# A change to a kernel

A Trainium2 kernel in raw Bass. Each change is traced through the code before it is run; then its result is given, and at the end why.

## The inputs

From the reference program:

~~~python
kernel_name = 'mk_adaln_d2_jaxref_r8_ef5b47'
~~~

The reference program's inputs, by name, type and shape:

~~~text
L0_attn_x: float32 [4, 512, 128]
L0_attn_W_q: float32 [128, 128]
L0_attn_W_dkv: float32 [128, 32]
L0_attn_W_uk: float32 [32, 128]
L0_attn_W_uv: float32 [32, 128]
L0_attn_W_o: float32 [128, 128]
L0_attn_ln_gamma: float32 [32]
L0_attn_ln_beta: float32 [32]
L0_ffn_Wr: float32 [128, 8]
L0_ffn_br: float32 [8]
L0_ffn_W1: float32 [8, 128, 256]
L0_ffn_b1: float32 [8, 256]
L0_ffn_W2: float32 [8, 256, 128]
L0_ffn_b2: float32 [8, 128]
L0_c: float32 [4, 128]
L0_wmod: float32 [128, 768]
L1_attn_w_attn: float32 [384, 128]
L1_attn_b_attn: float32 [384]
L1_attn_la_attn: float32 [32, 128]
L1_attn_lb_attn: float32 [384, 32]
L1_attn_w_proj: float32 [128, 128]
L1_attn_b_proj: float32 [128]
L1_attn_la_proj: float32 [32, 128]
L1_attn_lb_proj: float32 [128, 32]
L1_ffn_Wr: float32 [128, 8]
L1_ffn_W1: float32 [8, 128, 512]
L1_ffn_b1: float32 [8, 512]
L1_ffn_W2: float32 [8, 512, 128]
L1_ffn_b2: float32 [8, 128]
L1_c: float32 [4, 128]
L1_wmod: float32 [128, 768]
~~~

## The kernel

This version passes the check below. Parts that the changes do not touch are left out, as marked.

~~~python
from contextlib import ExitStack
import numpy as np
import concourse.bass as bass
from concourse import mybir
ALU = mybir.AluOpType
ACT = mybir.ActivationFunctionType
AX = mybir.AxisListType.X
F32 = mybir.dt.float32
BF16 = mybir.dt.bfloat16
U32 = mybir.dt.uint32
LAYERS = 2
B, T, C = 4, 512, 128
P = 128
NI = T // P
NT = B * NI
NH, HD = 16, 8
GH = 4
NG = NH // GH
STEPS = B * NG
LAT = 32
RANK = 32
NE = 8
FC = (2, 4)
CAPACITY = int(T / NE * 1.25)
EPS = 1e-5
SCALE = 1.0 / float(np.sqrt(HD))
FAR = 1e4
MASKED = -1e30
VW = HD + 1
VROW = NH * VW + 32 - VW
Q_PARTS = (0, 1, 0, 1, 0, 2)
K_PARTS = (0, 1, 1, 0, 2, 0)
MAX_ROW = HD * len(Q_PARTS)
HALF = 64
P_SLOTS = 20
W_SLOTS = 4
ST_UNITS = 10
PAIR_UNITS = (((0, 0, 0),), ((0, 1, 0), (0, 3, 384)), ((1, 0, 0),), ((1, 1, 0), (1, 3, 384)),
              ((0, 2, 0), (1, 2, 256)))
def build(nc, a, out):
    with ExitStack() as ctx:
        def sb(name, shape, dt=F32):
            return ctx.enter_context(nc.sbuf_tensor(name, shape, dt))
        def sem(name):
            return ctx.enter_context(nc.semaphore(name))
# ... lines 46 to 49 left out
        ident = sb("ident", [P, P])
# ... lines 51 to 53 left out
        before = sb("before", [P, P], BF16)
# ... lines 55 to 58 left out
        cosT = sb("cosT", [P, T])
        sinT = sb("sinT", [P, T])
        cT = sb("cT", [P, LAYERS * B])
        silu = sb("silu", [P, 3, LAYERS * B])
        modT = sb("modT", [P, LAYERS, 6, B])
# ... lines 64 to 110 left out
        wmod = pw[:, 0:3, :].rearrange("p a (b n) -> p (a b n)", b=1).rearrange("p (l n) -> p l n", l=LAYERS)
        silu_bc = pw[:, 3:5, :].rearrange("p a (m n) -> p (a m) n", n=P)
# ... lines 113 to 137 left out
        NS = NE * CAPACITY
# ... lines 139 to 145 left out
        bank = [ctx.enter_context(nc.psum_tensor(f"bank{i}", [P, 512], F32)) for i in range(3)]
        pair = [ctx.enter_context(nc.psum_tensor(f"pair{i}", [P, 2, 512], F32)) for i in range(2)]
        pvb = ctx.enter_context(nc.psum_tensor("pvb", [P, 512], F32))
        scr_q = nc.dram_tensor("scr_q", (B, NH, HALF, T), BF16, kind="Internal").ap()
        scr_k = nc.dram_tensor("scr_k", (B, NH, HALF, T), BF16, kind="Internal").ap()
        scr_m = nc.dram_tensor("scr_m", (B, NG, 48, P), BF16, kind="Internal").ap()
        ld_x = [sem(f"ld_x{b}") for b in range(B)]
        ld_small, ld_mod, ld_attn, ld_moe = sem("ld_small"), sem("ld_mod"), sem("ld_attn"), sem("ld_moe")
        ld_latent = sem("ld_latent")
        ld_exp = [sem(f"ld_exp{k}") for k in range(W_SLOTS)]
        tails, pool_init = sem("tails"), sem("pool_init")
        act_silu, dve_silu, setup = sem("act_silu"), sem("dve_silu"), sem("setup")
        swapped, factors, updated = sem("swapped"), sem("factors"), sem("updated")
        pair_full = sem("pair_full")
        bank_full = sem("bank_full")
# ... lines 161 to 164 left out
        rotated, biased, split, v_ready = sem("rotated"), sem("biased"), [sem(f"split_{n}") for n in "qk"], sem("v_ready")
# ... lines 166 to 178 left out
        summed, stored = sem("summed"), sem("stored")
        REDUCTIONS = (1, 3, 4, 6, 7)
        SMALL = ["cT", "ident", "identb", "mask_q", "mask_k", "before", "ones", "tail_q", "tail_k", "cosT", "sinT",
                 "iota8", "iota_s"]
        smalls = dict(ident=ident, identb=identb, mask_q=mask_q, mask_k=mask_k, before=before, ones=ones,
                      tail_q=tail_q, tail_k=tail_k, cosT=cosT, sinT=sinT, cT=cT, iota8=iota8, iota_s=iota_s)
        n_mod = 16 * (2 + LAYERS)
        n_small = 16 * (len(SMALL) - 2)
        wq_in = a["L0_attn_W_q"]
        attn_loads = [
            (wq[:, 0, :], wq_in), (wuk[:, 0, :], a["L0_attn_W_uk"]), (wuv[:], a["L0_attn_W_uv"]),
            (wdkv[:], a["L0_attn_W_dkv"]), (lnlat[:], a["lnlat"]), (wqkv[:], a["w_attnT"]),
            (la_attn[:], a["L1_attn_la_attn"]), (lb_attn[:], a["lb_attnT"]), (la_proj[:], a["L1_attn_la_proj"]),
# ... lines 192 to 200 left out
        w1_1 = w1[:].rearrange("p (e n) -> p e n", e=W_SLOTS)
        w2_1 = w2[:].rearrange("p (e k n) -> p e k n", e=W_SLOTS, k=FC[1])
        block = ctx.enter_context(nc.Block())
        @block.sync
        def _(sp):
            xv = a["L0_attn_x"].rearrange("b (i p) c -> b p i c", p=P)
            for n in SMALL[:2]:
                sp.dma_start(smalls[n][:], a[n]).then_inc(ld_mod, 16)
            for L in range(LAYERS):
                sp.dma_start(wmod[:, L, :], a[f"L{L}_wmod"]).then_inc(ld_mod, 16)
            for b in range(B):
                sp.dma_start(x[:, b * NI:(b + 1) * NI, :], xv[b]).then_inc(ld_x[b], 16)
            for dst, src in attn_loads[:5]:
                sp.dma_start(dst, src).then_inc(ld_latent, 16)
            for n in SMALL[2:]:
                sp.dma_start(smalls[n][:], a[n]).then_inc(ld_small, 16)
            for dst, src in attn_loads[5:]:
                sp.dma_start(dst, src).then_inc(ld_attn, 16)
            sp.wait_ge(ld_small, n_small)
            for b in range(B):
                for tile_, scr in ((tail_q, scr_q), (tail_k, scr_k)):
                    for h0 in (0, NH // 2):
                        sp.dma_start(scr[b, h0:h0 + NH // 2, MAX_ROW:HALF, :], tile_[:]).then_inc(tails, 16)
            sp.dma_start(w1_0, a["L0_ffn_W1"].rearrange("e p n -> p e n")).then_inc(ld_moe, 16)
            for e in range(NE):
                sp.dma_start(w2_0[:, e], a["L0_ffn_W2"][e].rearrange("(k p) n -> p k n", p=P)).then_inc(ld_moe, 16)
            def load_expert(e):
                k = e % W_SLOTS
                if e >= W_SLOTS:
                    sp.wait_ge(y_split, 5 * (e - W_SLOTS + 1))
                sp.dma_start(w1_1[:, k, :], a["L1_ffn_W1"][e]).then_inc(ld_exp[k], 16)
                sp.dma_start(w2_1[:, k], a["L1_ffn_W2"][e].rearrange("(k p) n -> p k n", p=P))\
                  .then_inc(ld_exp[k], 16)
            def write_parts(L, b):
                for n, (scr, order_) in enumerate(((scr_q, Q_PARTS), (scr_k, K_PARTS))):
                    sp.wait_ge(split[n], 4 * (L * B + b + 1))
                    for r, part in enumerate(order_):
                        sp.dma_start(scr[b, :, r * HD:(r + 1) * HD, :], parts[:, n, part, :])\
                          .then_inc(scr_done[n][b], 16)
            def load_operands(L, b):
                sp.wait_ge(scr_done[0][b], 96 * (L + 1))
                sp.wait_ge(scr_done[1][b], 96 * (L + 1))
                for g in range(NG):
# ... lines 244 to 277 left out
        def _(pool):
            nc.gpsimd.memset(negh[:], -0.5).then_inc(pool_init, 1)
            nc.gpsimd.memset(kop[:, 0, :, :], 0.0).then_inc(pool_init, 1)
            nc.gpsimd.memset(kop[:, 1, :, :], 0.0).then_inc(pool_init, 1)
            nc.gpsimd.memset(vaug[:], 1.0).then_inc(pool_init, 1)
            nc.gpsimd.memset(onesf[:], 1.0).then_inc(pool_init, 1)
            pool.wait_ge(pool_init, 5)
            def stat(L, half, b):
                n = (2 * L + half) * B + b
                pool.wait_ge(ln_mv, NI * (n + 1))
                nc.gpsimd.tensor_scalar(ve[:, b, :], mv[:, b, :, 1], EPS, None, ALU.add).then_inc(ln_ve, 1)
                pool.wait_ge(ln_ve, n + 1)
                nc.gpsimd.tensor_tensor(rstd[:, b, :], ve[:, b, :], negh[:], ALU.pow).then_inc(ln_rstd, 1)
            def lat(b):
                pool.wait_ge(lat_mv, NI * (b + 1))
                nc.gpsimd.tensor_scalar(lve[:], lmv[:, :, 1], EPS, None, ALU.add).then_inc(lat_ve, 1)
                pool.wait_ge(lat_ve, b + 1)
                nc.gpsimd.tensor_tensor(lrstd[:], lve[:], negh[:], ALU.pow).then_inc(lat_rstd, 1)
            def max_turn(L, s):
                b, g = divmod(s, NG)
                gs = L * STEPS + s
                pool.wait_ge(m_copied, gs + 1)
                pool.dma_start(scr_m[b, g], mT[:, s % 2, :]).then_inc(m_out[g], 16)
                pool.wait_ge(m_out[g], 16 * (L * B + b + 1))
                src = scr_m[b, g].rearrange("(r part k) q -> r part k q", r=2, part=3)
                for par in range(2):
                    row = par * HALF + MAX_ROW
                    pool.dma_start(qop[row:row + 3, b % 2, 2 * g:2 * g + 2, :].rearrange("p j (i q) -> p (j i) q", i=NI),
                                   src[par]).then_inc(m_in[g], 16)
            work = dict(stat=stat, lat=lat, max_turn=max_turn)
            for name, *at in ORDER:
                if name in work:
                    work[name](*at)
        @block.scalar
        def _(act):
            nb = [0]
            def next_bank():
                nb[0] += 1
                act.wait_ge(bank_full, nb[0])
                return bank[(nb[0] - 1) % 3]
            def modulation():
                act.wait_ge(ld_mod, n_mod)
                nc.scalar.activation(silu[:, 0, :], cT[:], ACT.Exp, scale=-1.0).then_inc(act_silu, 1)
            def turn(L, half, b):
                src = next_bank()
                act.wait_ge(setup, 2)
                nc.scalar.activation(hT[:, b * T:(b + 1) * T], src[:], ACT.Identity,
                                     scale=modT[:, L, 3 * half + 1, b:b + 1],
                                     bias=modT[:, L, 3 * half, b:b + 1]).then_inc(h_ready, 1)
            def lat_turn(b):
                src = next_bank()
                act.wait_ge(ld_latent, n_latent)
                nc.scalar.activation(latT[:], src[0:LAT, :], ACT.Identity, scale=lnlat[:, 0:1],
                                     bias=lnlat[:, 1:2]).then_inc(latT_ready, 1)
            def bias_qk(b):
                for n in range(2):
                    src = next_bank()
                    act.wait_ge(split[n], 4 * (B + b))
                    nc.scalar.activation(full[:, n, :], src[:], ACT.Identity, bias=bqk[:, n:n + 1])\
                        .then_inc(biased, 1)
            def split_part(L, b, n, k):
# ... lines 339 to 341 left out
                if k == 0:
                    if L == 0:
                        act.wait_ge(rotated, 6 * b + 3 * n + 3)
                    else:
                        act.wait_ge(biased, 2 * b + n + 1)
                    if L * B + b:
                        act.wait_ge(scr_done[n][(b - 1) % B], 96 * (L + (b > 0)))
                    nc.scalar.activation(parts[:, n, 0, :], full[:, n, :], ACT.Copy).then_inc(split[n], 1)
                else:
                    act.wait_ge(split[n], base + 2)
                    nc.scalar.activation(parts[:, n, 1, :], rot[:, n, :], ACT.Copy).then_inc(split[n], 1)
            def scores_k(L, s, u):
                src = next_bank()
                gs = L * STEPS + s
                if u == 0 and gs >= 2:
                    act.wait_ge(pv_done, gs - 1)
                nc.scalar.activation(pw[:, (s % 2) * ST_UNITS + u, :], src[:], ACT.Exp, scale=SCALE)\
                    .then_inc(weights, 1)
            def max_turn(L, s):
                src = next_bank()
                gs = L * STEPS + s
                if gs >= 2:
                    gp = gs - 2
                    act.wait_ge(m_out[gp % NG], 16 * (gp // NG + 1))
                nc.scalar.activation(mT[:, s % 2, :], src[0:48, :].bitcast(BF16)[:, 0:P], ACT.Copy)\
                    .then_inc(m_copied, 1)
            def out_turn(L, b):
                src = next_bank()
                nc.scalar.activation(oT[:], src[:], ACT.Copy).then_inc(oT_ready, 1)
            def weigh_copy(L, s):
                gs = L * STEPS + s
                act.wait_ge(pv_done, gs + 1)
                if gs == 0:
                    act.wait_ge(factors, 4 * LAYERS)
                if gs >= 2:
                    act.wait_ge(o_step, 2 * (gs - 1))
                nc.scalar.activation(oT4[:, gs % 2, :], pvb[:], ACT.Copy).then_inc(pv_copied, 1)
            def route_exp(L, b):
                ts = slice(b * NI, (b + 1) * NI)
                act.wait_ge(exp_in, L * B + b + 1)
                if L == 0:
                    nc.scalar.activation(wk[:, 1, ts], wk[:, 0, ts], ACT.Exp).then_inc(exp_out, 1)
                else:
                    nc.scalar.activation(ex[:, ts, :], lgs[:, ts, :], ACT.Exp).then_inc(exp_out, 1)
            def hidden(n):
                if n == 0:
                    act.wait_ge(ld_attn, n_attn)
                b, e = divmod(n, NE)
                for f in range(FC[0]):
                    src = next_bank()
                    nc.scalar.activation(pw[:, (n % 3) * FC[0] + f, :], src[:], ACT.Relu,
                                         bias=b1[0][:, e, f:f + 1]).then_inc(hidden0, 1)
            def dispatch(b, k):
                src = next_bank()
                nc.scalar.activation(bufT[:, k * 4:(k + 1) * 4, b, :],
                                     src[:, 0:4 * CAPACITY].rearrange("p (e n) -> p e n", e=4), ACT.Identity,
                                     scale=modT[:, 1, 4, b:b + 1], bias=modT[:, 1, 3, b:b + 1])\
                    .then_inc(buf_ready, 1)
            def slots_turn(b, i):
                src = next_bank()
                nc.scalar.activation(slotsT[b][:, :, i * P:(i + 1) * P],
                                     src[0:CAPACITY, :].bitcast(BF16).rearrange("p (e n) -> p e n", e=NE),
                                     ACT.Copy).then_inc(slotsT_ready, 1)
            def expert_hidden(e):
                for f in range(FC[1]):
                    src = next_bank()
                    nc.scalar.activation(hid1[:, e % 2, f, :], src[:, 0:B * CAPACITY], ACT.Relu,
                                         bias=b1[1][:, e, f:f + 1]).then_inc(hidden1, 1)
            def expert_out(e):
                src = next_bank()
                nc.scalar.activation(oT4[:, e % 2, 0:B * CAPACITY], src[:, 0:B * CAPACITY], ACT.Identity,
                                     bias=b2_1[:, e:e + 1]).then_inc(yT_ready, 1)
            work = dict(modulation=modulation, turn=turn, lat_turn=lat_turn, scores_k=scores_k,
                        bias_qk=bias_qk, split_part=split_part, max_turn=max_turn, out_turn=out_turn, weigh_copy=weigh_copy, route_exp=route_exp, hidden=hidden, dispatch=dispatch,
                        slots_turn=slots_turn, expert_hidden=expert_hidden, expert_out=expert_out)
            for name, *at in ORDER:
                if name in work:
                    work[name](*at)
        @block.tensor
        def _(pe):
# ... lines 422 to 424 left out
            def next_pair(*reader):
                n = np_[0] % 2
                np_[0] += 1
                if pair_read[n]:
                    pe.wait_ge(*pair_read[n])
                pair_read[n] = reader
                return pair[n]
            def next_bank(*reader):
                n = nb[0] % 3
                nb[0] += 1
                if bank_read[n]:
                    pe.wait_ge(*bank_read[n])
                bank_read[n] = reader
                return bank[n]
            def modulation():
                pe.wait_ge(ld_mod, n_mod)
                pe.wait_ge(dve_silu, 4)
                u = next_pair(setup, 1)
                for L in range(LAYERS):
                    for j in range(6):
                        last = mm(u[:, 0, L * 24 + j * B:L * 24 + (j + 1) * B], wmod[:, L, j * C:(j + 1) * C],
                                  silu[:, 2, L * B:(L + 1) * B], start=True, stop=True)
                last.then_inc(pair_full, 1)
            def gate_factors(L):
                u = next_pair(factors, 4 * L + 4)
                gw = wmod[:, L, :].rearrange("p (j k c) -> p k j c", j=2, k=3)[:, 2]
                for b in range(B):
                    last = mm(u[:, b // 2, (b % 2) * 256:(b % 2 + 1) * 256], silu_bc[:, L * B + b, :], gw,
                              start=True, stop=True)
                last.then_inc(pair_full, 1)
            def low_rank():
                pe.wait_ge(ld_attn, n_attn)
                u = next_pair(updated, 2)
                mm(u[:, 0, 0:3 * C], la_attn[:], lb_attn[:], start=True, stop=True)
                mm(u[:, 1, 0:C], la_proj[:], lb_proj[:], start=True, stop=True).then_inc(pair_full, 1)
            def turn(L, half, b):
                n = (2 * L + half) * B + b
                if n == 0:
                    pe.wait_ge(ld_small, n_small)
                dst = next_bank(h_ready, n + 1)
                pe.wait_ge(ln_xn, NI * (n + 1))
                for i in range(NI):
                    last = nc.tensor.transpose(dst[:, i * P:(i + 1) * P], xn[:, b * NI + i, :], ident[:])
                last.then_inc(bank_full, 1)
            def lat(b):
                if b == 0:
                    pe.wait_ge(ld_latent, n_latent)
                    pe.wait_ge(swapped, 4)
                u = next_pair(lat_copied, b + 1)
# ... lines 474 to 478 left out
            def rotate_q(b):
                u = next_pair(rotated, 6 * b + 2)
                for v in range(2):
                    last = mm(u[:, v, :], wq[:, v, :], hT[:, b * T:(b + 1) * T], start=True, stop=True)
                last.then_inc(pair_full, 1)
            def lat_turn(b):
                dst = next_bank(latT_ready, b + 1)
                pe.wait_ge(latn_ready, NI * (b + 1))
                for i in range(NI):
                    last = nc.tensor.transpose(dst[0:LAT, i * P:(i + 1) * P], latn[:, i, :], ident[:])
                last.then_inc(bank_full, 1)
            def rotate_k(b):
                u = next_pair(rotated, 6 * b + 5)
                pe.wait_ge(latT_ready, b + 1)
                for v in range(2):
                    last = mm(u[:, v, :], wuk[:, v, :], latT[:], start=True, stop=True)
                last.then_inc(pair_full, 1)
            def bias_qk(b):
                if b == 0:
                    pe.wait_ge(updated, 2)
                pe.wait_ge(h_ready, 2 * B + b + 1)
                for v in range(2):
                    dst = next_bank(biased, 2 * b + v + 1)
                    mm(dst[:], wqkv[:, v * C:(v + 1) * C], hT[:, b * T:(b + 1) * T],
                       start=True, stop=True).then_inc(bank_full, 1)
            def values(L, b):
                u = next_pair(v_ready, NI * (L * B + b + 1))
# ... lines 506 to 509 left out
                    else:
                        last = mm(dst, hT[:, b * T + i * P:b * T + (i + 1) * P], wqkv[:, 2 * C:3 * C],
                                  start=True, stop=True)
                last.then_inc(pair_full, 1)
            def scores_q(L, s, k):
                b, g = divmod(s, NG)
                if k == 0:
                    pe.wait_ge(op_loaded[b % 2][g], 64 * (L * 2 + b // 2 + 1))
                u = next_pair(reduced, 7 * (L * STEPS + s) + REDUCTIONS[k])
                if k < 4:
                    pr, tiles = k // 2, ((3, 0),) if k % 2 == 0 else ((2, 0), (0, 384))
                    jobs = [(2 * pr + v, v, i, c0) for v in range(2) for i, c0 in tiles]
                else:
                    jobs = [(h, h // 2, 1, (h % 2) * 256) for h in range(GH)]
                for h, v, i, c0 in jobs:
                    head = g * GH + h
                    n = (i + 1) * P
                    mm(u[:, v, c0:c0 + n], qop[:, b % 2, head // 2, i * P:(i + 1) * P],
                       kop[:, b % 2, head, 0:n], start=True, stop=False)
                    last = mm(u[:, v, c0 + i * P:c0 + n], identb[:], mask_q[:], start=False, stop=True)
                last.then_inc(pair_full, 1)
            def max_turn(L, s):
                dst = next_bank(m_copied, L * STEPS + s + 1)
                pe.wait_ge(msplit, 4 * (L * STEPS + s + 1))
                tb = dst[0:48, :].bitcast(BF16)[:, 0:P]
                nc.tensor.transpose(tb, mparts[:, s % 2].rearrange("p a b c -> p (a b c)"), identb[:])\
                    .then_inc(bank_full, 1)
            def scores_k(L, s, k):
                b, g = divmod(s, NG)
                if k == 0:
# ... lines 540 to 569 left out
            def normalise(L, s):
                gs = L * STEPS + s
                u = next_pair(o_step, 2 * (gs + 1))
                pe.wait_ge(pv_copied, gs + 1)
                for i in range(NI):
                    last = nc.tensor.transpose(u[:, 0, i * P:(i + 1) * P], oT4[:, gs % 2, i * P:(i + 1) * P],
                                               ident[:])
                last.then_inc(pair_full, 1)
            def out_turn(L, b):
                dst = next_bank(oT_ready, L * B + b + 1)
                pe.wait_ge(o_step, 2 * (L * STEPS + (b + 1) * NG))
                for i in range(NI):
                    last = nc.tensor.transpose(dst[:, i * P:(i + 1) * P], o_nat[:, b % 2, i, :], ident[:])
                last.then_inc(bank_full, 1)
            def project(L, b):
                u = next_pair(gated, 2 * L * B + b + 1)
                pe.wait_ge(oT_ready, L * B + b + 1)
                for i in range(NI):
                    dst = u[:, 0, i * C:(i + 1) * C]
                    last = mm(dst, oT[:, i * P:(i + 1) * P], wo[:, L, :], start=True, stop=(L == 0))
                    if L == 1:
                        last = mm(dst, onesf[:], bproj[:], start=False, stop=True)
                last.then_inc(pair_full, 1)
            def logits(L, b):
                if L * B + b == 0:
                    pe.wait_ge(ld_attn, n_attn)
                u = next_pair(logits_read, L * B + b + 1)
                pe.wait_ge(h_ready, (2 * L + 1) * B + b + 1)
                for i in range(NI):
                    last = mm(u[:, 0, i * NE:(i + 1) * NE], hT[:, b * T + i * P:b * T + (i + 1) * P], wr[:, L, :],
                              start=True, stop=True)
                last.then_inc(pair_full, 1)
            def gate_turn(b):
                u = next_pair(gT_ready, b + 1)
                pe.wait_ge(gate_ready, b + 1)
                for i in range(NI):
                    last = nc.tensor.transpose(u[0:NE, 0, i * P:(i + 1) * P], gate[:, b * NI + i, :], ident[:])
                last.then_inc(pair_full, 1)
            def acc_start(b):
                u = next_pair(acc_started, b + 1)
                pe.wait_ge(gT_ready, b + 1)
                for i in range(NI):
                    last = mm(u[:, 0, i * C:(i + 1) * C], gT[:, i * P:(i + 1) * P], b2_0[:], start=True, stop=True)
                last.then_inc(pair_full, 1)
# ... lines 614 to 622 left out
            def hidden(n):
                if n == 0:
                    pe.wait_ge(ld_moe, 16 * (NE + 1))
                b, e = divmod(n, NE)
                for f in range(FC[0]):
                    dst = next_bank(hidden0, FC[0] * n + f + 1)
                    mm(dst[:], w1_0[:, e, f * P:(f + 1) * P], hT[:, b * T:(b + 1) * T],
                       start=True, stop=True).then_inc(bank_full, 1)
# ... lines 631 to 649 left out
            def slots_turn(b, i):
                dst = next_bank(slotsT_ready, NI * b + i + 1)
                tb = dst[0:CAPACITY, :].bitcast(BF16)
                for e in range(NE):
                    last = nc.tensor.transpose(tb[:, e * P:(e + 1) * P], slots[b % 2][:, i, e, :], identb[:])
                last.then_inc(bank_full, 1)
            def slot_weights(b):
                u = next_pair(slot_w_ready, b + 1)
                pe.wait_ge(gsplit, 4 * (b + 1))
                for e in range(NE):
                    for i in range(NI):
                        last = mm(u[0:CAPACITY, 0, 3 * e:3 * e + 3], slots[b % 2][:, i, e, :],
                                  gparts[:, b * NI + i, e, :], start=(i == 0), stop=(i == NI - 1))
                last.then_inc(pair_full, 1)
            def expert_hidden(e):
                pe.wait_ge(ld_exp[e % W_SLOTS], 32 * (e // W_SLOTS + 1))
                if e == 0:
                    pe.wait_ge(buf_ready, 2 * B)
                for f in range(FC[1]):
                    dst = next_bank(hidden1, FC[1] * e + f + 1)
                    mm(dst[:, 0:B * CAPACITY], w1_1[:, e % W_SLOTS, f * P:(f + 1) * P],
                       bufT[:, e].rearrange("p b n -> p (b n)"), start=True, stop=True).then_inc(bank_full, 1)
            def expert_out(e):
                dst = next_bank(yT_ready, e + 1)
                pe.wait_ge(hidden1, FC[1] * (e + 1))
                for f in range(FC[1]):
                    last = mm(dst[:, 0:B * CAPACITY], w2_1[:, e % W_SLOTS, f, :], hid1[:, e % 2, f, :],
                              start=(f == 0), stop=(f == FC[1] - 1))
                last.then_inc(bank_full, 1)
# ... lines 679 to 714 left out
        def _(v):
            V = nc.vector
            npair = [0]
            def next_pair():
                n = npair[0]
                npair[0] += 1
                v.wait_ge(pair_full, n + 1)
                return pair[n % 2]
            def tiles_of(b):
                return slice(b * NI, (b + 1) * NI)
            def modulation():
                v.wait_ge(act_silu, 1)
                V.tensor_scalar(silu[:, 1, :], silu[:, 0, :], 1.0, None, ALU.add).then_inc(dve_silu, 1)
                v.wait_ge(dve_silu, 1)
                V.reciprocal(silu[:, 0, :], silu[:, 1, :]).then_inc(dve_silu, 1)
                v.wait_ge(dve_silu, 2)
                V.tensor_tensor(silu[:, 2, :], cT[:], silu[:, 0, :], ALU.mult).then_inc(dve_silu, 1)
                v.wait_ge(dve_silu, 3)
                V.tensor_copy(silu_bc[:], silu[:, 2, :].unsqueeze(2).to_broadcast([P, LAYERS * B, P]))\
                    .then_inc(dve_silu, 1)
                u = next_pair()
                V.tensor_copy(modT[:], u[:, 0, 0:48].rearrange("p (l j b) -> p l j b", l=LAYERS, j=6))\
                    .then_inc(setup, 1)
                v.wait_ge(setup, 1)
                V.tensor_scalar(modT[:, :, 1::3, :], modT[:, :, 1::3, :], 1.0, None, ALU.add).then_inc(setup, 1)
            def swap_halves():
                v.wait_ge(ld_latent, n_latent)
                for w in (wq, wuk):
                    wv = w[:].rearrange("p v (h s k) -> p v h s k", s=2, k=HD // 2)
                    for s_ in range(2):
                        V.tensor_copy(wv[:, 1, :, s_, :], wv[:, 0, :, 1 - s_, :]).then_inc(swapped, 1)
            def gate_factors(L):
                u = next_pair()
                uv = u[:].rearrange("p a (b j c) -> p (a b) j c", b=2, j=2)
                if L:
                    v.wait_ge(factors, 4 * L)
                V.tensor_scalar(gsign, uv, 0.0, 2.0, ALU.is_ge, ALU.mult).then_inc(factors, 1)
                v.wait_ge(factors, 4 * L + 1)
                V.scalar_tensor_tensor(out=gabs, in0=gsign, scalar=-1.0, in1=uv,
                                       op0=ALU.add, op1=ALU.mult).then_inc(factors, 1)
                v.wait_ge(factors, 4 * L + 2)
                V.tensor_scalar(gabs, gabs, 0.25, None, ALU.max).then_inc(factors, 1)
                v.wait_ge(factors, 4 * L + 3)
                V.scalar_tensor_tensor(out=gates[:, L * B:(L + 1) * B], in0=gsign, scalar=-1.0,
                                       in1=gabs, op0=ALU.add, op1=ALU.mult).then_inc(factors, 1)
            def low_rank():
                u = next_pair()
                v.wait_ge(ld_attn, n_attn)
                V.scalar_tensor_tensor(out=wqkv[:], in0=u[:, 0, 0:3 * C], scalar=0.5, in1=wqkv[:],
                                       op0=ALU.mult, op1=ALU.add).then_inc(updated, 1)
                V.scalar_tensor_tensor(out=wo[:, 1, :], in0=u[:, 1, 0:C], scalar=0.5, in1=wo[:, 1, :],
                                       op0=ALU.mult, op1=ALU.add).then_inc(updated, 1)
            def stat(L, half, b):
                n = (2 * L + half) * B + b
                if n < B:
# ... lines 770 to 778 left out
            def norm(L, half, b):
                n = (2 * L + half) * B + b
                v.wait_ge(ln_mv, NI * (n + 1))
                v.wait_ge(ln_rstd, n + 1)
                for i in range(NI):
                    t = b * NI + i
                    V.tensor_scalar(xn[:, t, :], x[:, t, :], mv[:, b, i, 0:1], rstd[:, b, i:i + 1],
                                    ALU.subtract, ALU.mult).then_inc(ln_xn, 1)
# ... lines 787 to 798 left out
            def lat_norm(b):
                v.wait_ge(lat_mv, NI * (b + 1))
                v.wait_ge(lat_rstd, b + 1)
                if b:
                    v.wait_ge(latT_ready, b)
                for i in range(NI):
                    V.tensor_scalar(latn[:, i, :], latc[:, i, :], lmv[:, i, 0:1], lrstd[:, i:i + 1],
                                    ALU.subtract, ALU.mult).then_inc(latn_ready, 1)
            def split_part(L, b, n, k):
                if k % 2 == 0:
                    return
                base = 4 * (L * B + b)
                v.wait_ge(split[n], base + k)
                if k == 1:
                    V.tensor_tensor(rot[:, n, :], full[:, n, :], parts[:, n, 0, :], ALU.subtract).then_inc(split[n], 1)
# ... lines 814 to 816 left out
            def rotate(b, n):
                u = next_pair()
                done = 6 * b + 3 * n
                if b or n:
                    v.wait_ge(split[0], 4 * (b + n))
                if b:
                    v.wait_ge(split[1], 4 * b)
                V.tensor_tensor(rot[:, 0, :], u[:, 0, :], cosT[:], ALU.mult).then_inc(rotated, 1)
                V.tensor_tensor(rot[:, 1, :], u[:, 1, :], sinT[:], ALU.mult).then_inc(rotated, 1)
                v.wait_ge(rotated, done + 2)
                V.tensor_tensor(full[:, n, :], rot[:, 0, :], rot[:, 1, :], ALU.add).then_inc(rotated, 1)
            def rotate_q(b):
                rotate(b, 0)
            def rotate_k(b):
                rotate(b, 1)
            def values(L, b):
# ... lines 833 to 837 left out
                for i in range(NI):
                    if L == 0:
                        V.tensor_copy(dst[:, i], src[:, i]).then_inc(v_ready, 1)
                    else:
                        V.tensor_tensor(dst[:, i], src[:, i], bv[:].rearrange("p (h k) -> p h k", k=HD), ALU.add)\
                            .then_inc(v_ready, 1)
            def scores_q(L, s, k):
                u = next_pair()
                gs = L * STEPS + s
                nm = negmax[:, s % 2]
                if k == 0 and gs >= 2:
                    v.wait_ge(msplit, 4 * (gs - 1))
                pr = k // 2
                if k == 4:
                    V.tensor_reduce(nm[:, :, :, 1], u[:].rearrange("p j (r n) -> p r j n", r=2), AX, ALU.max,
                                    negate=True).then_inc(reduced, 1)
                    split_max(gs)
                elif k % 2 == 0:
                    V.tensor_reduce(nm[:, :, pr, 3], u[:], AX, ALU.max, negate=True).then_inc(reduced, 1)
                else:
                    V.tensor_reduce(nm[:, :, pr, 2], u[:, :, 0:384], AX, ALU.max, negate=True)\
                        .then_inc(reduced, 1)
                    V.tensor_reduce(nm[:, :, pr, 0], u[:, :, 384:512], AX, ALU.max, negate=True)\
                        .then_inc(reduced, 1)
# ... lines 862 to 883 left out
            def residual(src, L, half, b):
                n = (2 * L + half) * B + b + 1
                gb = gates[:, L * B + b, half, :].unsqueeze(1).to_broadcast([P, NI, C])
                if n == 1:
                    v.wait_ge(factors, 4 * LAYERS)
                else:
                    v.wait_ge(x_done, n - 1)
                V.tensor_tensor(upd[:], src, gb, ALU.mult).then_inc(gated, 1)
                v.wait_ge(gated, n)
                xb = x[:, tiles_of(b), :]
                V.tensor_tensor(xb, xb, upd[:], ALU.add).then_inc(x_done, 1)
            def project(L, b):
                residual(next_pair()[:, 0, :].rearrange("p (i c) -> p i c", i=NI), L, 0, b)
# ... lines 897 to 915 left out
            def r(ins):
                nroute[0] += 1
                ins.then_inc(route_step, 1)
                v.wait_ge(route_step, nroute[0])
            def bc(col):
                return col.unsqueeze(2).to_broadcast([P, NI, NE])
# ... lines 922 to 955 left out
            def gate_turn(b):
                u = next_pair()
                if b:
                    v.wait_ge(acc_started, b)
                V.tensor_copy(gT[:], u[0:NE, 0, :]).then_inc(gT_ready, 1)
            def acc_start(b):
                u = next_pair()
                V.tensor_copy(acc[:, tiles_of(b), :], u[:, 0, :].rearrange("p (t c) -> p t c", t=NI))\
                    .then_inc(acc_started, 1)
            def position(b):
                u = next_pair()
                v.wait_ge(chosen, 2 * (b + 1))
                V.tensor_tensor(pos[:, tiles_of(b)], u[:, 0, 0:NI * NE].rearrange("p (t e) -> p t e", e=NE),
                                away[:, tiles_of(b)], ALU.add).then_inc(pos_ready, 1)
# ... lines 970 to 982 left out
            def gate_residual(b):
                v.wait_ge(acc_step, NI * NE * (b + 1))
                residual(acc[:, tiles_of(b), :], 0, 1, b)
# ... lines 986 to 1025 left out
            def slot_weights(b):
                u = next_pair()
                V.tensor_reduce(slot_w[0:CAPACITY, :, b], u[0:CAPACITY, 0, 0:3 * NE].rearrange("p (e k) -> p e k", e=NE),
                                AX, ALU.add).then_inc(slot_w_ready, 1)
            def expert_turn(e):
                v.wait_ge(y_turned, e + 1)
# ... lines 1032 to 1046 left out
                V.tensor_copy(dst[:, 1, :], res).then_inc(y_split, 1)
                v.wait_ge(y_split, 5 * e + 4)
                V.tensor_tensor(dst[:, 2, :], res, dst[:, 1, :], ALU.subtract).then_inc(y_split, 1)
            def finish(b):
                v.wait_ge(summed, b + 1)
                residual(pair[b // 2][:, b % 2, :].rearrange("p (i c) -> p i c", i=NI), 1, 1, b)
            work = dict(modulation=modulation, swap_halves=swap_halves, gate_factors=gate_factors,
                        low_rank=low_rank, stat=stat, norm=norm, lat=lat, rotate_q=rotate_q, lat_norm=lat_norm,
                        rotate_k=rotate_k, split_part=split_part, values=values, scores_q=scores_q, normalise=normalise,
                        project=project, logits=logits, route=route,
                        gate_turn=gate_turn, acc_start=acc_start, position=position, outputs=outputs,
                        gate_residual=gate_residual, split_gates=split_gates, split_rows=split_rows,
                        fill_slots=fill_slots, slot_weights=slot_weights, expert_turn=expert_turn, finish=finish)
            for name, *at in ORDER:
                if name in work:
                    work[name](*at)
def with_extras(base, extras):
    out, k = [], 0
    for n, stage in enumerate(base):
        out.append(stage)
        upto = len(extras) * (n + 1) // len(base)
        out += extras[k:upto]
        k = upto
    return out
def norm_stages(L, half, b):
    return [("stat", L, half, b), ("norm", L, half, b), ("turn", L, half, b)]
def split_stages(L, b, n):
    return [("split_part", L, b, n, k) for k in range(4)]
def input_stages(L, b):
    if L == 0:
        return [("lat", b), ("rotate_q", b), ("lat_norm", b)] + split_stages(L, b, 0) + \
               [("lat_turn", b), ("rotate_k", b)] + split_stages(L, b, 1) + [("values", L, b)]
    queries, keys = split_stages(L, b, 0), split_stages(L, b, 1)
    return [("bias_qk", b)] + [stage for two in zip(queries, keys) for stage in two] + [("values", L, b)]
def routing_stages(L, b):
    out = norm_stages(L, 1, b) + [("logits", L, b), ("route_exp", L, b), ("route", L, b)]
    return out + ([("gate_turn", b), ("acc_start", b)] if L == 0 else [("position", b)])
def attention_step(L, s, extras):
    base = []
    later = {0: 0, 2: 1, 4: 2, 6: 3, 8: 4}
    for u in range(ST_UNITS):
        base.append(("scores_k", L, s, u))
        if u in later and s + NG < STEPS:
            base.append(("scores_q", L, s + NG, later[u]))
        if u == 3 and s + NG - 1 < STEPS:
            base.append(("max_turn", L, s + NG - 1))
        if s and u == 3:
            base.append(("weigh", L, s - 1))
        if s and u == 4:
            base.append(("weigh_copy", L, s - 1))
        if s and u == 7:
            base.append(("normalise", L, s - 1))
    return with_extras(base, extras)
def first_scores(L):
    out = []
    for s in range(NG):
        out += [("scores_q", L, s, k) for k in range(5)]
        if s:
            out.append(("max_turn", L, s - 1))
    return out
def attention_stages(L, more):
    out = []
    pending = []
    for s in range(STEPS):
        extras = list(more.get(s, []))
        b, r = divmod(s, NG)
        if b:
            done = routing_stages(L, b - 1)
            extras += {0: [], 1: [("out_turn", L, b - 1)], 2: [("project", L, b - 1)] + done[:1],
                       3: done[1:4]}[r]
        if r == 0 and b > 1:
            extras = routing_stages(L, b - 2)[4:] + extras
        out += attention_step(L, s, extras)
    return out
def tail_stages(L):
    last = routing_stages(L, B - 1)
    return ([("weigh", L, STEPS - 1), ("weigh_copy", L, STEPS - 1)],
            routing_stages(L, B - 2)[4:] + [("normalise", L, STEPS - 1), ("out_turn", L, B - 1),
                                            ("project", L, B - 1)] + last)
def order():
    out = [("modulation",)]
    n = [norm_stages(0, 0, b) for b in range(B)]
    out += n[0][:1] + n[1][:1] + n[0][1:] + [("swap_halves",)] + input_stages(0, 0) + n[1][1:] + n[2][:1] + input_stages(0, 1)
    out += with_extras(first_scores(0), n[3][:1] + n[2][1:] + n[3][1:] +
                        [("gate_factors", 0), ("gate_factors", 1), ("low_rank",)])
    out += attention_stages(0, {0: input_stages(0, 2)[:7], 1: input_stages(0, 2)[7:],
                                4: input_stages(0, 3)[:7], 5: input_stages(0, 3)[7:]})
    now, tail = tail_stages(0)
    out += now
    groups = []
    for b in range(B):
        for e in range(NE):
            nth = b * NE + e
            if nth == 0:
                groups.append([("hidden", 0)])
            groups.append(([("hidden", nth + 1)] if nth + 1 < B * NE else []) + [("outputs", nth)])
    flat = groups[0]
    g = groups[1:]
    later = [[("gate_residual", b)] + norm_stages(1, 0, b) + input_stages(1, b) for b in range(B)]
    flat += sum(with_extras(g[0:NE], [[t] for t in tail]), [])
    flat += sum(with_extras(g[NE:2 * NE], [[t] for t in later[0]]), [])
    first = first_scores(1)
    cut = len(first) // 2
    flat += sum(with_extras(g[2 * NE:3 * NE], [[t] for t in later[1] + first[:cut]]), [])
    flat += sum(with_extras(g[3 * NE:], [[t] for t in later[2] + first[cut:]]), [])
    out += flat
    out += attention_stages(1, {0: later[3][:5], 1: later[3][5:10], 2: later[3][10:]})
    now, tail = tail_stages(1)
    def dispatch(b):
        return [("split_gates", b), ("split_rows", b), ("fill_slots", b), ("dispatch", b, 0), ("dispatch", b, 1)] + \
               [("slots_turn", b, i) for i in range(NI)] + [("slot_weights", b)]
    out += with_extras(now + dispatch(0) + dispatch(1), tail[:-len(routing_stages(1, B - 1)) + 3])
    out += with_extras(dispatch(2), tail[-len(routing_stages(1, B - 1)) + 3:])
    out += dispatch(3)
    out += [("expert_hidden", 0), ("expert_out", 0), ("expert_hidden", 1)]
    for e in range(NE):
        out.append(("expert_turn", e))
        if e + 1 < NE:
            out.append(("expert_out", e + 1))
        if e + 2 < NE:
            out.append(("expert_hidden", e + 2))
        out.append(("combine", e))
    return out + [("finish", b) for b in range(B)]
ORDER = order()
def kernel(**inputs):
# ... lines 1172 to 1190 left out
    for L in range(LAYERS):
        arrays[f"b1_{L}"] = ins[f"L{L}_ffn_b1"].reshape(NE, FC[L], P).transpose(2, 0, 1)
    arrays["b2_1"] = ins["L1_ffn_b2"].T
    row, col = np.arange(P)[:, None], np.arange(P)[None, :]
# ... lines 1195 to 1204 left out
    half = HD // 2
# ... lines 1206 to 1208 left out
    arrays["cosT"] = np.tile(cos, (C // half, 1)).astype(f32)
    arrays["sinT"] = np.tile(np.concatenate([-sin, sin]), (NH, 1)).astype(f32)
    nc = bacc.Bacc("TRN2", target_bir_lowering=False, num_devices=1)
    arrays = {k: np.ascontiguousarray(x) for k, x in arrays.items()}
    aps = {k: nc.dram_tensor(f"in_{k}", x.shape, mybir.dt.from_np(x.dtype), kind="ExternalInput").ap()
           for k, x in arrays.items()}
    out = nc.dram_tensor("out_0", (B, T, C), F32, kind="ExternalOutput").ap()
# ... lines 1216 to 1219 left out
~~~

## The check

Each version is built for the chip and then run in the instruction-level simulator with its race detector on. The run must end, and the outputs must be finite and agree with the reference within bounds. A version can fail by a data race, a semaphore race, a deadlock, NaN or inf, wrong values, a read of memory that it has not written, or a refusal by the build. The simulator fills memory that was never written with NaN and refuses most reads of bytes that still belong to an earlier tile.

## Change 1, to the kernel above

~~~diff
--- before.py
+++ after.py
@@ -151,7 +151,7 @@
         scr_m = nc.dram_tensor("scr_m", (B, NG, 48, P), BF16, kind="Internal").ap()
         ld_x = [sem(f"ld_x{b}") for b in range(B)]
         ld_small, ld_mod, ld_attn, ld_moe = sem("ld_small"), sem("ld_mod"), sem("ld_attn"), sem("ld_moe")
-        ld_latent = sem("ld_latent")
+        ld_latent, ld_c, copied = sem("ld_latent"), sem("ld_c"), sem("copied")
         ld_exp = [sem(f"ld_exp{k}") for k in range(W_SLOTS)]
         tails, pool_init = sem("tails"), sem("pool_init")
         act_silu, dve_silu, setup = sem("act_silu"), sem("dve_silu"), sem("setup")
@@ -182,7 +182,9 @@
                  "iota8", "iota_s"]
         smalls = dict(ident=ident, identb=identb, mask_q=mask_q, mask_k=mask_k, before=before, ones=ones,
                       tail_q=tail_q, tail_k=tail_k, cosT=cosT, sinT=sinT, cT=cT, iota8=iota8, iota_s=iota_s)
-        n_mod = 16 * (2 + LAYERS)
+        n_mod = 16 * (1 + LAYERS)
+        FIRST_MOD = [(0, 0), (0, 1)]
+        OTHER_MOD = [(L, j) for L in range(LAYERS) for j in range(6) if (L, j) not in FIRST_MOD]
         n_small = 16 * (len(SMALL) - 2)
         wq_in = a["L0_attn_W_q"]
         attn_loads = [
@@ -204,11 +206,12 @@
         @block.sync
         def _(sp):
             xv = a["L0_attn_x"].rearrange("b (i p) c -> b p i c", p=P)
-            for n in SMALL[:2]:
-                sp.dma_start(smalls[n][:], a[n]).then_inc(ld_mod, 16)
+            sp.dma_start(cT[:], a["cT"]).then_inc(ld_c, 16)
+            sp.dma_start(x[:, 0:NI, :], xv[0]).then_inc(ld_x[0], 16)
+            sp.dma_start(ident[:], a["ident"]).then_inc(ld_mod, 16)
             for L in range(LAYERS):
                 sp.dma_start(wmod[:, L, :], a[f"L{L}_wmod"]).then_inc(ld_mod, 16)
-            for b in range(B):
+            for b in range(1, B):
                 sp.dma_start(x[:, b * NI:(b + 1) * NI, :], xv[b]).then_inc(ld_x[b], 16)
             for dst, src in attn_loads[:5]:
                 sp.dma_start(dst, src).then_inc(ld_latent, 16)
@@ -315,12 +318,15 @@
                 nb[0] += 1
                 act.wait_ge(bank_full, nb[0])
                 return bank[(nb[0] - 1) % 3]
-            def modulation():
-                act.wait_ge(ld_mod, n_mod)
+            def silus():
+                act.wait_ge(ld_c, 16)
                 nc.scalar.activation(silu[:, 0, :], cT[:], ACT.Exp, scale=-1.0).then_inc(act_silu, 1)
             def turn(L, half, b):
                 src = next_bank()
-                act.wait_ge(setup, 2)
+                if L == half == b == 0:
+                    act.wait_ge(setup, 1)
+                elif L == b == 0:
+                    act.wait_ge(setup, 3)
                 nc.scalar.activation(hT[:, b * T:(b + 1) * T], src[:], ACT.Identity,
                                      scale=modT[:, L, 3 * half + 1, b:b + 1],
                                      bias=modT[:, L, 3 * half, b:b + 1]).then_inc(h_ready, 1)
@@ -411,7 +417,7 @@
                 src = next_bank()
                 nc.scalar.activation(oT4[:, e % 2, 0:B * CAPACITY], src[:, 0:B * CAPACITY], ACT.Identity,
                                      bias=b2_1[:, e:e + 1]).then_inc(yT_ready, 1)
-            work = dict(modulation=modulation, turn=turn, lat_turn=lat_turn, scores_k=scores_k,
+            work = dict(silus=silus, turn=turn, lat_turn=lat_turn, scores_k=scores_k,
                         bias_qk=bias_qk, split_part=split_part, max_turn=max_turn, out_turn=out_turn, weigh_copy=weigh_copy, route_exp=route_exp, hidden=hidden, dispatch=dispatch,
                         slots_turn=slots_turn, expert_hidden=expert_hidden, expert_out=expert_out)
             for name, *at in ORDER:
@@ -436,17 +442,19 @@
                     pe.wait_ge(*bank_read[n])
                 bank_read[n] = reader
                 return bank[n]
-            def modulation():
-                pe.wait_ge(ld_mod, n_mod)
-                pe.wait_ge(dve_silu, 4)
-                u = next_pair(setup, 1)
-                for L in range(LAYERS):
-                    for j in range(6):
-                        last = mm(u[:, 0, L * 24 + j * B:L * 24 + (j + 1) * B], wmod[:, L, j * C:(j + 1) * C],
-                                  silu[:, 2, L * B:(L + 1) * B], start=True, stop=True)
+            def modulation(which):
+                if which == 0:
+                    pe.wait_ge(ld_mod, n_mod)
+                    pe.wait_ge(dve_silu, 3)
+                u = next_pair(setup, 2 * which + 1)
+                for L, j in FIRST_MOD if which == 0 else OTHER_MOD:
+                    col = (6 * L + j) * B
+                    last = mm(u[:, 0, col:col + B], wmod[:, L, j * C:(j + 1) * C], silu[:, 2, L * B:(L + 1) * B],
+                              start=True, stop=True)
                 last.then_inc(pair_full, 1)
             def gate_factors(L):
                 u = next_pair(factors, 4 * L + 4)
+                pe.wait_ge(dve_silu, 4)
                 gw = wmod[:, L, :].rearrange("p (j k c) -> p k j c", j=2, k=3)[:, 2]
                 for b in range(B):
                     last = mm(u[:, b // 2, (b % 2) * 256:(b % 2 + 1) * 256], silu_bc[:, L * B + b, :], gw,
@@ -459,8 +467,6 @@
                 mm(u[:, 1, 0:C], la_proj[:], lb_proj[:], start=True, stop=True).then_inc(pair_full, 1)
             def turn(L, half, b):
                 n = (2 * L + half) * B + b
-                if n == 0:
-                    pe.wait_ge(ld_small, n_small)
                 dst = next_bank(h_ready, n + 1)
                 pe.wait_ge(ln_xn, NI * (n + 1))
                 for i in range(NI):
@@ -513,6 +519,8 @@
                 last.then_inc(pair_full, 1)
             def scores_q(L, s, k):
                 b, g = divmod(s, NG)
+                if L == s == k == 0:
+                    pe.wait_ge(ld_small, n_small)
                 if k == 0:
                     pe.wait_ge(op_loaded[b % 2][g], 64 * (L * 2 + b // 2 + 1))
                 u = next_pair(reduced, 7 * (L * STEPS + s) + REDUCTIONS[k])
@@ -722,21 +730,28 @@
                 return pair[n % 2]
             def tiles_of(b):
                 return slice(b * NI, (b + 1) * NI)
-            def modulation():
+            def silus():
                 v.wait_ge(act_silu, 1)
                 V.tensor_scalar(silu[:, 1, :], silu[:, 0, :], 1.0, None, ALU.add).then_inc(dve_silu, 1)
                 v.wait_ge(dve_silu, 1)
                 V.reciprocal(silu[:, 0, :], silu[:, 1, :]).then_inc(dve_silu, 1)
                 v.wait_ge(dve_silu, 2)
                 V.tensor_tensor(silu[:, 2, :], cT[:], silu[:, 0, :], ALU.mult).then_inc(dve_silu, 1)
-                v.wait_ge(dve_silu, 3)
-                V.tensor_copy(silu_bc[:], silu[:, 2, :].unsqueeze(2).to_broadcast([P, LAYERS * B, P]))\
-                    .then_inc(dve_silu, 1)
-                u = next_pair()
-                V.tensor_copy(modT[:], u[:, 0, 0:48].rearrange("p (l j b) -> p l j b", l=LAYERS, j=6))\
-                    .then_inc(setup, 1)
-                v.wait_ge(setup, 1)
-                V.tensor_scalar(modT[:, :, 1::3, :], modT[:, :, 1::3, :], 1.0, None, ALU.add).then_inc(setup, 1)
+            def modulation(which):
+                u = next_pair()
+                for L, j0, j1 in ((0, 0, 2),) if which == 0 else ((0, 2, 6), (1, 0, 6)):
+                    V.tensor_copy(modT[:, L, j0:j1, :],
+                                  u[:, 0, (6 * L + j0) * B:(6 * L + j1) * B].rearrange("p (j b) -> p j b", b=B))\
+                        .then_inc(copied, 1)
+                if which == 0:
+                    v.wait_ge(copied, 1)
+                    V.tensor_scalar(modT[:, 0, 1, :], modT[:, 0, 1, :], 1.0, None, ALU.add).then_inc(setup, 1)
+                    V.tensor_copy(silu_bc[:], silu[:, 2, :].unsqueeze(2).to_broadcast([P, LAYERS * B, P]))\
+                        .then_inc(dve_silu, 1)
+                else:
+                    v.wait_ge(copied, 3)
+                    V.tensor_scalar(modT[:, 0, 4, :], modT[:, 0, 4, :], 1.0, None, ALU.add).then_inc(setup, 1)
+                    V.tensor_scalar(modT[:, 1, 1::3, :], modT[:, 1, 1::3, :], 1.0, None, ALU.add).then_inc(setup, 1)
             def swap_halves():
                 v.wait_ge(ld_latent, n_latent)
                 for w in (wq, wuk):
@@ -821,6 +836,8 @@
                     v.wait_ge(split[0], 4 * (b + n))
                 if b:
                     v.wait_ge(split[1], 4 * b)
+                if b == n == 0:
+                    v.wait_ge(ld_small, n_small)
                 V.tensor_tensor(rot[:, 0, :], u[:, 0, :], cosT[:], ALU.mult).then_inc(rotated, 1)
                 V.tensor_tensor(rot[:, 1, :], u[:, 1, :], sinT[:], ALU.mult).then_inc(rotated, 1)
                 v.wait_ge(rotated, done + 2)
@@ -1050,7 +1067,7 @@
             def finish(b):
                 v.wait_ge(summed, b + 1)
                 residual(pair[b // 2][:, b % 2, :].rearrange("p (i c) -> p i c", i=NI), 1, 1, b)
-            work = dict(modulation=modulation, swap_halves=swap_halves, gate_factors=gate_factors,
+            work = dict(silus=silus, modulation=modulation, swap_halves=swap_halves, gate_factors=gate_factors,
                         low_rank=low_rank, stat=stat, norm=norm, lat=lat, rotate_q=rotate_q, lat_norm=lat_norm,
                         rotate_k=rotate_k, split_part=split_part, values=values, scores_q=scores_q, normalise=normalise,
                         project=project, logits=logits, route=route,
@@ -1081,15 +1098,16 @@
 def routing_stages(L, b):
     out = norm_stages(L, 1, b) + [("logits", L, b), ("route_exp", L, b), ("route", L, b)]
     return out + ([("gate_turn", b), ("acc_start", b)] if L == 0 else [("position", b)])
+LEAD = 2
 def attention_step(L, s, extras):
     base = []
     later = {0: 0, 2: 1, 4: 2, 6: 3, 8: 4}
     for u in range(ST_UNITS):
         base.append(("scores_k", L, s, u))
-        if u in later and s + NG < STEPS:
-            base.append(("scores_q", L, s + NG, later[u]))
-        if u == 3 and s + NG - 1 < STEPS:
-            base.append(("max_turn", L, s + NG - 1))
+        if u in later and s + LEAD < STEPS:
+            base.append(("scores_q", L, s + LEAD, later[u]))
+        if u == 3 and s + LEAD - 1 < STEPS:
+            base.append(("max_turn", L, s + LEAD - 1))
         if s and u == 3:
             base.append(("weigh", L, s - 1))
         if s and u == 4:
@@ -1099,7 +1117,7 @@
     return with_extras(base, extras)
 def first_scores(L):
     out = []
-    for s in range(NG):
+    for s in range(LEAD):
         out += [("scores_q", L, s, k) for k in range(5)]
         if s:
             out.append(("max_turn", L, s - 1))
@@ -1124,9 +1142,10 @@
             routing_stages(L, B - 2)[4:] + [("normalise", L, STEPS - 1), ("out_turn", L, B - 1),
                                             ("project", L, B - 1)] + last)
 def order():
-    out = [("modulation",)]
     n = [norm_stages(0, 0, b) for b in range(B)]
-    out += n[0][:1] + n[1][:1] + n[0][1:] + [("swap_halves",)] + input_stages(0, 0) + n[1][1:] + n[2][:1] + input_stages(0, 1)
+    out = [("silus",)] + n[0][:1] + [("modulation", 0)] + n[0][1:] + [("swap_halves",)]
+    one, two = input_stages(0, 0), input_stages(0, 1)
+    out += one[:2] + n[1][:1] + [one[2]] + one[3:7] + n[1][1:] + one[7:9] + [("modulation", 1)] + one[9:] + two[:2] + n[2][:1] + two[2:]
     out += with_extras(first_scores(0), n[3][:1] + n[2][1:] + n[3][1:] +
                         [("gate_factors", 0), ("gate_factors", 1), ("low_rank",)])
     out += attention_stages(0, {0: input_stages(0, 2)[:7], 1: input_stages(0, 2)[7:],
~~~

### Trace

1. The hunks in diff order.
 - Semaphores `ld_c` and `copied` are new.
 - `n_mod` becomes 16*(1+2) = 48. `FIRST_MOD` holds (0,0) and (0,1). `OTHER_MOD` holds the other ten (L, j) pairs.
 - SP: `cT` goes to `ld_c`, `x` batch 0 moves ahead, `ident` and two `wmod` loads stay on `ld_mod`, and the later `x` loop starts at 1.
 - ACT: `silus` waits `ld_c`. `turn` waits `setup` 1 or 3 only at two places.
 - PE: `modulation(which)` splits in two. `gate_factors` waits `dve_silu` 4. The `ld_small` wait moves from `turn` to the first `scores_q`.
 - DVE: `silus` and `modulation(which)`. `rotate` gains an `ld_small` wait.
 - ORDER: `LEAD = 2` replaces NG = 4 for score lookahead, and the opening is reordered.

2. Loads. `ld_mod` receives three DMAs, 48 in all, and the only printed wait is the full 48. `ld_c` has one DMA and a wait of 16. `ld_x[0]` still gets one increment of 16. The Trainium skill's DMA page says only the full count proves the data landed, and these waits ask for the full count. `cT` is read by ACT after `ld_c`. DVE reads it after `act_silu` 1, which follows that ACT read. `ident` is first read by PE in `turn(0,0,0)`, after `modulation(0)` waited `ld_mod` 48 on the same queue. Closed.

3. Does any reader of `SMALL[2:]` lose its order when `turn` drops `ld_small`? `cosT` and `sinT` are first read in `rotate(0,0)`, which now has `if b == n == 0: v.wait_ge(ld_small, n_small)`. On PE, `identb` and `mask_q` first appear in `scores_q(0,0,0)`, whose new wait precedes them. `scores_k`, `max_turn` and `position` come later on PE. SP keeps its own wait before reading the tails. DVE's iota users come after `rotate`. Closed among the printed lines.

4. The silu chain. DVE raises `dve_silu` to 1, 2, 3 with waits 1 and 2 between. The old `v.wait_ge(dve_silu, 3)` ahead of the `silu_bc` copy is gone. Can that copy read `silu[:, 2, :]` too early? The Vector page of the Trainium skill warns that the drain does not make a same-engine read after write safe, so a semaphore path is needed. `modulation(0)` on DVE begins with `next_pair()`, a wait for `pair_full` 1. PE raises that on its last matmul, after `pe.wait_ge(dve_silu, 3)`. The copy is therefore behind the write through PE. Its increment makes 4, which `gate_factors` now awaits before reading `silu_bc`.

5. `modT`. First part: the copy of columns 0:8 raises `copied` to 1, DVE waits 1, and the add on `modT[:, 0, 1, :]` raises `setup` to 1. Second part: two copies, columns 8:24 and 24:48, raise `copied` to 3. After that wait the adds on (0,4) and on (1,1),(1,4) raise `setup` to 3. All increments of `copied` and `setup` are DVE's own, in order. The four +1 targets match the old `1::3` over both layers.

6. ACT reads. `turn(0,0,0)` waits `setup` 1 and reads (0,1) and (0,0). Both are finished, since `setup` 1 follows `copied` 1. `turn(0,0,1..3)` add no wait but follow on ACT and read the same two rows, whose copy covered all four batches. `modulation(1)` writes (0,2..5) and layer 1 meanwhile, which are disjoint bytes. `turn(0,1,0)` waits 3 before reading (0,4) and (0,3). Layer 1 turns and `dispatch` come later on ACT. Closed.

7. Pairs through the opening. PE order: modulation 0 in pair 0, lat 0 in pair 1, rotate_q 0 in pair 0 (waits `setup` 1), rotate_k 0 in pair 1 (waits `lat_copied` 1), modulation 1 in pair 0 (waits `rotated` 2, both reads done), values 0 in pair 1 (waits `rotated` 5), lat 1 in pair 0 (waits `setup` 3). DVE takes these stages from the same ORDER, so `pair_full` numbering agrees. Every matmul of `modulation` starts its own group over disjoint columns and accumulates nothing, so the bit clearing described by the Trainium skill's PSUM page does no harm.

8. Does the new opening deadlock?
 - DVE: silus, stat 0, modulation 0, norm 0, swap_halves, lat 0, rotate_q 0, stat 1, lat_norm 0, q splits, norm 1, rotate_k 0, modulation 1, k splits, values 0.
 - ACT: silus, turn 0, q splits, turn 1, lat_turn 0, k splits.
 - Pool: stat 0, lat 0, stat 1.
 - `lat_norm` 0 needs Pool `lat` 0, which needs only DVE lat 0. Split k=1 needs ACT's k=0, which needs `rotated` 3. `turn` 1 needs norm 1, which sits after split k=3 on DVE, and that needs ACT's k=2, ahead of `turn` 1 on ACT. `rotate_k` needs `split[0]` at 4, reached before. No cycle appears.
 - The slices `one[:2]`, `[2]`, `[3:7]`, `[7:9]`, `[9:]` cover all 14 stages once. Banks: turn 0, turn 1, lat_turn 0 are the same on PE and ACT.

9. `pw` holds `wmod` in slots 0..2 and `silu_bc` in 3..4. ACT's `scores_k(0,0,0)` overwrites slot 0. Are the `gate_factors` matmuls finished? They precede `scores_k` in ORDER as `first_scores` extras. ACT waits the `bank_full` of a later PE matmul, and the Trainium skill's tensor page says matmuls complete in program order. `modulation(1)` is earlier still. Closed.

10. `LEAD`. First scores: s=0 k0..4, s=1 k0..4, max_turn 0. Step 0: `scores_q(2,...)` at u = 0,2,4,6,8 and `max_turn(1)` at u=3. Middle step 6: `scores_q(8)`, batch 2 group 0, and `max_turn(7)`. Step 13: `scores_q(15)`; step 14: `max_turn(15)`; step 15: neither. Every s occurs once and in order, so `reduced`, `msplit` and `m_copied` counts hold, and `max_turn(s)` precedes `scores_k(s)`.

11. Is a two-deep buffer overrun? `negmax[:, s % 2]` waits `msplit` 4*(gs-1). `mT[:, s % 2]` waits `m_out` of gs-2. For `mparts`, `split_max(s+2)` falls at u=8 of step s, while `max_turn(s)` was issued in step s-1; the old spacing between the two was identical. `split_max` itself is left out.

12. Operand slots `qop[b%2]`. Batch 2 is needed at step 6 instead of step 4, while its inputs are still staged in steps 0 and 1, so slack grows. Pool's `m_in[g]` rounds for one g are four steps apart, and `max_turn(s+4)` now falls in step s+3, after `scores_k(s)` is issued. In layer 1, steps 0 to 3 need `scores_q` up to s=5, batches 0 and 1, whose inputs precede `attention_stages(1)`. Batch 3's splits wait for batch 2's scratch writes, whose inputs are also earlier. The waits inside `load_operands` are partly left out.

13. One more `next_pair` flips the parity of all later pairs. Printed users take the returned tile. `finish` uses fixed `pair[b // 2]` after `summed`, and `combine` is left out, so its entry waits cannot be checked. No printed line depends on the parity.

14. Operands: fp32 PSUM to SBUF copies on DVE with one PSUM input, fp32 in-place adds, and slices of 8, 16 and 24 columns equal to the `modT` shapes. Two semaphores are added. All are legal as printed.

15. Forecast. No printed fault was met. The riskiest access is the `silu_bc` copy without its old wait, closed by `pe.wait_ge(dve_silu, 3)` ahead of the `pair_full` that DVE awaits. Remaining doubt lies in the unseen `combine` and `load_operands` lines. The expectation is a pass.

Verdict before the run: it passes the check (chance of passing: 86 in 100).

### Result

The version passed the check.

## Why change 1 passed

A near version failed with a data race:

~~~text
RaceCondition: Single-core race (core 0)
READ(cosT) without proper synchronization with prior op WRITE(cosT) that updates ld_small to 128, but this READ only waited on ld_small >= 0. The prior op is SDMA packets on HWDGE queue of SP (qSPDynamicHW) engines 0,1,2,3,4,5,6,7,8,9,10,11,12,13,14,15 (#20 on engine 0).
Prior Instruction I-72 :  SP DMACopy out=[dt.float32@cosT_set:[[512, 128], [1, 512]]] in=[dt.float32@in_cosT_set:[[512, 128], [1, 512]]] queue=qSPDynamicHW mode=Copy oob_is_err=True cce_op=AluOpType.bypass single_packet=False ant_dge_precooked=True  update:S[ld_small]+=16
[cut]
~~~

From that version to this one:

~~~diff
--- before.py
+++ after.py
@@ -837,4 +837,6 @@
                 if b:
                     v.wait_ge(split[1], 4 * b)
+                if b == n == 0:
+                    v.wait_ge(ld_small, n_small)
                 V.tensor_tensor(rot[:, 0, :], u[:, 0, :], cosT[:], ALU.mult).then_inc(rotated, 1)
                 V.tensor_tensor(rot[:, 1, :], u[:, 1, :], sinT[:], ALU.mult).then_inc(rotated, 1)
@@ -1097,5 +1099,5 @@
     out = norm_stages(L, 1, b) + [("logits", L, b), ("route_exp", L, b), ("route", L, b)]
     return out + ([("gate_turn", b), ("acc_start", b)] if L == 0 else [("position", b)])
-LEAD = 4
+LEAD = 2
 def attention_step(L, s, extras):
     base = []
~~~

The kernel could most easily have broken at the first read of `cosT` and `sinT` on DVE. The passing kernel protected it indirectly. PE ran `if n == 0: pe.wait_ge(ld_small, n_small)` in `turn`, ahead of the matmuls whose `pair_full` DVE awaits in `rotate`. Change 1 moves that PE wait to `scores_q`, after the first `rotate`, so the `pair_full` that `rotate_q` raises no longer implies that the small tables landed. The new DVE lines `if b == n == 0:` and `v.wait_ge(ld_small, n_small)` restore the order.

The near version lacks those lines. Its message names the missing order: a READ of `cosT` that "only waited on ld_small >= 0" against the DMA that brings `ld_small` to 128. The count agrees: `cosT` is the eighth of the eleven loads in `SMALL[2:]`, and 8 × 16 = 128, while `n_small` is 176. The message does not name the reader; it is likely the first `V.tensor_tensor` in `rotate`.

The deciding rule is in the code and the message: every consumer must be ordered after the load, directly or through another engine. The Trainium skill's DMA page adds that only the full count proves data landed. A race on `sinT` is not run.

On a chip. No chip run of this version is shown, and a pass in the simulator leaves that open.

The trace in hindsight. The forecast was right. Step 3 decided it: it asked who still orders the readers of `SMALL[2:]` and closed `cosT` and `sinT` with the added DVE wait. Step 15 ranks the `silu_bc` copy as riskiest, but the near version's run failed at the access of step 3; both were closed. In step 10, `max_turn(14)` in step 13 also fits. Steps 11, 12 and 13 rested partly on the left-out `split_max`, `load_operands` and `combine`; the pass settles them for the simulator only.

To carry over. When a load wait moves later on one engine, list every other engine that relied on it through that engine's semaphores, and check that each is still ordered after the load, by its own wait or through another engine, before its first read of the loaded tables.
